# A change to a kernel

A Trainium2 kernel in raw Bass. Each change is traced through the code before it is run; then its result is given, and at the end why.

## The inputs

From the reference program:

~~~python
kernel_name = 'mk_decoder_postln_d1_seqx_r8_bb0b5a'
~~~

The reference program's inputs, by name, type and shape:

~~~text
x: float32 [16, 128, 128]
ctx_1024: float32 [16, 128, 128]
L0_attn_Wq: float32 [128, 128]
L0_attn_bq: float32 [128]
L0_attn_Wk: float32 [128, 128]
L0_attn_bk: float32 [128]
L0_attn_Wv: float32 [128, 128]
L0_attn_bv: float32 [128]
L0_attn_Wo: float32 [128, 128]
L0_attn_bo: float32 [128]
L0_attn_Weq: float32 [128, 128]
L0_attn_beq: float32 [128]
L0_attn_Wek: float32 [128, 128]
L0_attn_bek: float32 [128]
L0_attn_amp_w: float32 [16, 128]
L0_attn_amp_b: float32 [16]
L0_attn_ph_w: float32 [16, 128]
L0_attn_ph_b: float32 [16]
L0_attn_mix_w: float32 [16, 8, 8]
L0_attn_mix_b: float32 [16, 8]
L0_attn_ln_g: float32 [128]
L0_attn_ln_b: float32 [128]
L0_xattn_Wq: float32 [128, 128]
L0_xattn_bq: float32 [128]
L0_xattn_Wk: float32 [128, 128]
L0_xattn_bk: float32 [128]
L0_xattn_Wv: float32 [128, 128]
L0_xattn_bv: float32 [128]
L0_xattn_Wo: float32 [128, 128]
L0_xattn_bo: float32 [128]
L0_ffn_gate_w: float32 [16, 128]
L0_ffn_w1: float32 [16, 128, 64]
L0_ffn_w3: float32 [16, 128, 64]
L0_ffn_w2: float32 [16, 64, 128]
~~~

## The kernel

This version passes the check below. Parts that the changes do not touch are left out, as marked.

~~~python
import math
from contextlib import ExitStack
import concourse.bass as bass
from concourse import mybir
F32 = mybir.dt.float32
BF16 = mybir.dt.bfloat16
U8 = mybir.dt.uint8
ACT = mybir.ActivationFunctionType
ALU = mybir.AluOpType
AX = mybir.AxisListType
NB = 16
S = 128
D = 128
H = 16
HD = D // H
NE = 16
INTER = 64
# ... lines 18 to 24 left out
NG = H // GH
Q_PART = (0, 0, 0, 1, 1, 2)
# ... lines 27 to 29 left out
KC = NE * INTER // 128
TC = 512
NCH = NB * S // TC
# ... lines 33 to 51 left out
def slot_batch(n):
    return Batch2(n // 4, n % 4)
# ... lines 54 to 56 left out
def build(nc, a, k, out):
    with ExitStack() as ctx:
        def sb(name, shape, dt=F32):
            return ctx.enter_context(nc.sbuf_tensor(name, shape, dt))
        def sem(name):
            return ctx.enter_context(nc.semaphore(name))
        ident = sb("ident", [128, 128])
        neg_ident = sb("neg_ident", [128, 128], BF16)
# ... lines 65 to 72 stand in the diff
        bias_perm = sb("bias_perm", [7, D])
        mix_n = sb("mix_n", [128, HD])
        mix_bd_n = sb("mix_bd_n", [128, H, HD])
        mix_bd = sb("mix_bd", [128, D])
        bv_cols = sb("bv_cols", [128, 128])
# ... lines 78 to 81 left out
        gate_t = sb("gate_t", [128, NE])
# ... lines 83 to 93 left out
        x_t = sb("x_t", [128, NB * S])
        c_t = sb("c_t", [128, NB * S])
# ... lines 96 to 105 left out
        w1 = sb("w1", [128, NE * INTER])
        w3 = sb("w3", [128, NE * INTER])
        w2 = sb("w2", [128, KC, D])
        pf = sb("pf", [128, 2, 2, S])
        rest = sb("rest", [128, 2, 2, S])
        parts = [sb(f"parts{p}", [128, 2, 3, 2, S], BF16) for p in range(2)]
        stk = [sb(f"stk{p}", [128, 2, H, 2, S], BF16) for p in range(2)]
        stk2 = [stk[k % 2][:].rearrange("p a h u t -> p a (h u t)")[:, :, k // 2 * H * S:k // 2 * H * S + H * S]
                .rearrange("p a (h t) -> p a h t", t=S) for k in range(4)]
        scr1 = nc.dram_tensor("parts1_dram", (NB, 2, 3, 128, 2, S), BF16, kind="Internal").ap()
        scr2 = nc.dram_tensor("parts2_dram", (NB, 2, 3, 128, S), BF16, kind="Internal").ap()
# ... lines 117 to 120 left out
        decayed_e = sb("decayed_e", [128, 2, GH, S])
        shift = sb("shift", [128, 2, GH], BF16)
        top = sb("top", [128, 2, H], BF16)
        top_t = sb("top_t", [128, 2, S], BF16)
        prob = [sb(f"prob{p}", [128, GH, S]) for p in range(2)]
        prob_t = [sb(f"prob_t{p}", [128, GH, S]) for p in range(2)]
        prob2 = prob + prob_t
        pvs = sb("pvs", [128, NG, S])
# ... lines 129 to 137 left out
        zero_col = sb("zero_col", [128, 1])
        stats = sb("stats", [128, 2, 6])
        mv = sb("mv", [128, 2, 2])
        veps = sb("veps", [128, 2])
        rstd = sb("rstd", [128, 2])
# ... lines 143 to 154 stand in the diff
        fveps = sb("fveps", [128, 4])
        frstd = sb("frstd", [128, 4])
        fout = sb("fout", [128, 4, D])
        x1 = x_tok
        x2 = c_tok
        bank = [ctx.enter_context(nc.psum_tensor(f"bank{i}", [128, 512], F32)) for i in range(8)]
# ... lines 161 to 170 left out
        in_ffn = sem("in_ffn")
# ... lines 172 to 177 left out
        stored = sem("stored")
        class Layer:
            def __init__(self, n, kinds, spills):
# ... lines 181 to 197 left out
                self.shifted = sem(f"shifted{n}")
# ... lines 199 to 204 left out
                self.pv_ev = sem(f"pv_ev{n}")
# ... lines 206 to 214 left out
        L1, L2 = Layer(1, slice(0, 2), 1), Layer(2, slice(0, 1), 1)
        zeroed = [sem("zeroed0"), sem("zeroed1"), sem("zeroed2")]
        TAIL1, TAIL2 = 3, 5
        root = [sem("root0"), sem("root1")]
# ... lines 219 to 224 left out
        turn1 = sem("turn1")
        turn1_ev = sem("turn1_ev")
        x1_out = sem("x1_out")
        v2_mm = sem("v2_mm")
        v2_ready = sem("v2_ready")
# ... lines 230 to 236 stand in the diff
        route_t = sem("route_t")
        route_ev = sem("route_ev")
        gate_mm = sem("gate_mm")
# ... lines 240 to 246 stand in the diff
        inner_g = sem("inner_g")
        frs = sem("frs")
        FT = 10
# ... lines 250 to 259 stand in the diff
            sp.dma_start(ident[:], k["ident"]).then_inc(in_const, 16)
            def load_x(c, done):
                sp.dma_start(x_tok[:, 4 * c:4 * c + 4, :],
                             a["x"][4 * c:4 * c + 4].rearrange("b t d -> t b d")).then_inc(done, 16)
            names = ["L0_attn_Wq", "L0_attn_Weq", "L0_attn_Wk", "L0_attn_Wek", "L0_attn_Wv",
                     "L0_attn_Wo", "L0_xattn_Wq", "L0_xattn_Wk", "L0_xattn_Wv", "L0_xattn_Wo"]
            for i, n in enumerate(names):
                sp.dma_start(wn[:, i, :], a[n]).then_inc(in_qk if i < 4 else in_w, 16)
                if i == 3:
                    load_x(0, in_x0)
            for c in range(1, 4):
                load_x(c, in_x)
            for c in range(4):
# ... lines 273 to 279 stand in the diff
                             a["L0_ffn_w3"].rearrange("e h i -> h e i")).then_inc(in_ffn, 16)
                sp.dma_start(w2[:], a["L0_ffn_w2"].rearrange("(c e) i h -> (e i) c h", e=2)).then_inc(in_ffn, 16)
            def spill(L, b):
                sp.wait_ge(L.low, b.n + 1)
                if L is L1:
                    sp.dma_start(scr1[bass.ds(b.n, 1)].rearrange("b a c p u t -> p (b a c) u t"),
                                 parts[b.par][:].rearrange("p a c u t -> p (a c) u t")).then_inc(L.spilled[b.par], 16)
                else:
                    sp.dma_start(scr2[bass.ds(b.n, 1)].rearrange("b a c p t -> p (b a c) t"),
                                 parts[b.par][:, :, :, 0, :].rearrange("p a c t -> p (a c) t")
                                 ).then_inc(L.spilled[b.par], 16)
            def stack(L, b):
                sp.wait_ge(L.spilled[b.par], b.pair * L.spill_step + L.spill_step)
                if L is L1:
                    if not isinstance(b.n, int) or b.n >= 2:
                        sp.wait_ge(L.scores, NG * b.n - NG)
                    stacked = L.stacked[b.par]
                else:
                    if not isinstance(b.n, int) or b.n >= 4:
                        sp.wait_ge(L.shifted, NG * b.n - 3 * NG)
                    else:
                        sp.wait_ge(L1.scores, NG * NB - (NG if b.n == 0 else 0))
                    stacked = L.stacked[b.buf]
                if L is L1:
                    src = scr1[bass.ds(b.n, 1)].rearrange("b a c (f h) u t -> a (b c) f (h u t)", h=H)
                    dst = stk[b.par][:].rearrange("p a h u t -> p a (h u t)")
                else:
                    src = scr2[bass.ds(b.n, 1)].rearrange("b a c (f h) t -> a (b c) f (h t)", h=H)
                    dst = stk2[b.buf].rearrange("p a h t -> p a (h t)")
                n = HD
                for at, reps in ((0, 3), (3, 2), (5, 1)):
                    part = Q_PART[at]
                    for r in range(reps):
                        sp.dma_start(dst[(at + r) * n:(at + r + 1) * n, 0, :], src[0, part]
                                     ).then_inc(stacked, 16)
                    sp.dma_start(dst[at * n:(at + reps) * n, 1, :],
                                 src[1, 0:reps].rearrange("c r x -> (c r) x")
                                 ).then_inc(stacked, 16)
            def pair1(p):
                for par in range(2):
# ... lines 320 to 322 left out
                    if isinstance(p, int) and p == 0:
                        sp.wait_ge(zeroed[par], 1)
# ... lines 325 to 328 left out
            with sp.Fori(1, NB // 2 - 1) as p:
# ... lines 330 to 335 left out
                        spill(L2, b.back(-1))
                    stack(L2, b)
            spill(L2, Batch2(0, 0))
            quad2(0)
# ... lines 340 to 348 stand in the diff
            def rows(dst, src):
                n = src.shape[0]
                pool.dma_start(dst, src.unsqueeze(0).broadcast_to([128, n])).then_inc(in_rows, 16)
            for r, n in enumerate(("L0_attn_bq", "L0_attn_beq", "L0_attn_bk", "L0_attn_bek", "L0_xattn_bq",
                                   "L0_xattn_bk", "L0_attn_bv")):
                pool.dma_start(bias_rows[r:r + 1, :], a[n].unsqueeze(0)).then_inc(in_bias, 16)
# ... lines 355 to 363 left out
            pool.memset(stk[1][:].rearrange("p a h u t -> p (a h u t)").bitcast(F32), 0.0).then_inc(zeroed[1], 1)
# ... lines 365 to 369 left out
            def remainder(L, b):
# ... lines 371 to 373 left out
                pool.tensor_tensor(rest[:, :, L.kinds, :], pf[:, :, L.kinds, :], parts[b.par][:, :, 0, L.kinds, :],
                                   ALU.subtract).then_inc(L.rest, 1)
            def lowest(L, b):
                pool.wait_ge(L.mid, b.n + 1)
                with nc.allow_low_precision(reason="the third of three parts"):
                    pool.tensor_tensor(parts[b.par][:, :, 2, L.kinds, :], rest[:, :, L.kinds, :],
                                       parts[b.par][:, :, 1, L.kinds, :], ALU.subtract).then_inc(L.low, 1)
            def mix_values(b):
# ... lines 382 to 385 left out
                row = vsz[:, bass.ds(b.n, 1), :].rearrange("p b n -> p (b n)")
                val = row[:, 0:D]
                sup = row[:, D:2 * D].rearrange("p (h f) -> p h f", f=HD)
                c1 = coef[:, 0, bass.ds(b.n, 1), :].rearrange("p b h -> p (b h)").unsqueeze(2)
                c2 = coef[:, 1, bass.ds(b.n, 1), :].rearrange("p b h -> p (b h)").unsqueeze(2)
                ma = mixa[:].rearrange("p (h f) -> p h f", f=HD)
                mb = mixb[:].rearrange("p (h f) -> p h f", f=HD)
                pool.tensor_tensor(ma, sup, c1.broadcast_to([128, H, HD]), ALU.mult).then_inc(L1.v_step, 1)
                pool.tensor_tensor(mb[:, :, 1:HD], sup[:, :, 0:HD - 1], c2.broadcast_to([128, H, HD - 1]),
                                   ALU.mult).then_inc(L1.v_step, 1)
                pool.tensor_tensor(mb[:, :, 0:1], sup[:, :, HD - 1:HD], c2, ALU.mult).then_inc(L1.v_step, 1)
# ... lines 397 to 401 left out
            def inverse_root(b, which):
# ... lines 403 to 416 left out
                pool.tensor_tensor(neg_bias[:, c], neg_mean[:, c], rstd[:, c], ALU.mult).then_inc(root[which], 1)
            def gain_and_sum(b):
                pool.wait_ge(centre, b.n + 1)
                pool.tensor_tensor(gained[:], centred[:], ln_g[:], ALU.mult).then_inc(gain, 1)
# ... lines 421 to 425 left out
            def power(L, b, which, step, per, steps):
                pool.wait_ge(L.tail, b.n * steps + step)
# ... lines 428 to 454 left out
            pool.tensor_tensor(xb_all[:], x_tok[:], bo1[:].unsqueeze(1).broadcast_to([128, NB, D]),
                               ALU.add).then_inc(pool_set, 1)
            pool.tensor_tensor(xl_all[:], x_tok[:], ln_b[:].unsqueeze(1).broadcast_to([128, NB, D]),
# ... lines 458 to 461 left out
            with pool.Fori(3, 6) as p:
                pair1(p)
            pair1(6)
            def residual_bias(lo, hi):
                pool.wait_ge(x1_out, hi)
                pool.tensor_tensor(xb_all[:, lo:hi, :], x1[:, lo:hi, :],
                                   bo2[:].unsqueeze(1).broadcast_to([128, hi - lo, D]), ALU.add).then_inc(xb2, 1)
            def values2(b):
# ... lines 470 to 474 left out
                pool.tensor_copy(vmix[b.par][:, :, 0, :],
                                 v2_all[:, bass.ds(b.n, 1), :].rearrange("p b (h f) -> p (b h) f", f=HD)
                                 ).then_inc(L2.v_ready, 1)
            def slot2(b):
                if b.back(5).live:
                    power(L2, b.back(5), 0, 4, 1, TAIL2)
                if b.back(-3).live:
                    remainder(L2, b.back(-3))
                if b.back(1).live:
                    values2(b.back(1))
                if b.back(-3).live:
                    lowest(L2, b.back(-3))
# ... lines 487 to 498 left out
            slot2(slot_batch(0))
            slot1(9, 0)
            slot2(slot_batch(1))
            residual_bias(8, 12)
            slot1(9, 1)
            slot2(slot_batch(2))
            slot1(10, 0)
            slot2(slot_batch(3))
            residual_bias(12, NB)
            slot2(slot_batch(4))
            with pool.Fori(1, 3) as q:
                for i4 in range(1, 5):
# ... lines 511 to 519 stand in the diff
                if not isinstance(b.n, int) or b.n >= 1:
                    pe.wait_ge(L.proj_ev, b.n * 2)
                    if decayed:
                        pe.wait_ge(L.ent_ev, b.n * 2)
                    elif not isinstance(b.n, int) or b.n >= 5:
                        pe.wait_ge(L.top_t_ev, b.n - 4)
                xt = x_t[:, bass.ds(b.n * S, S)]
                if decayed:
                    for side in range(2):
                        for ent in range(2):
                            m = pe.matmul(bank[6][:, 256 * side + 128 * ent:256 * side + 128 * ent + 128],
                                          wqk1[:, side, ent, :, :].rearrange("p f h -> p (f h)"),
                                          xt, start=True, stop=True)
                else:
                    pe.matmul(bank[6][:, 0:128], xw_t[:, 0, :], xt, start=True, stop=True)
                    m = pe.matmul(bank[6][:, 128:256], xw_t[:, 1, :], c_t[:, bass.ds(b.n * S, S)],
                                  start=True, stop=True)
                m.then_inc(L.proj_done, 1)
            def score(b, g):
# ... lines 539 to 543 left out
                for j in range(GH):
                    m = pe.matmul(bank[g % 2][:, 128 * j:128 * j + 128], stk[b.par][:, 0, GH * g + j, 0, :],
                                  stk[b.par][:, 1, GH * g + j, 0, :], start=(j == 0), stop=True,
# ... lines 547 to 549 left out
                for j in range(GH):
                    m = pe.matmul(bank[2][:, 128 * j:128 * j + 128], stk[b.par][:, 0, GH * g + j, 1, :],
                                  stk[b.par][:, 1, GH * g + j, 1, :], start=True, stop=True)
                m.then_inc(L1.scores, 1)
            def subtract_max(b, g):
                u = b.n * NG + g
                pe.wait_ge(L1.maxed, u + 1)
                pe.matmul(bank[g % 2][:].rearrange("p (h t) -> p h t", h=GH), neg_ident[:],
                          shift[:, g % 2, :].unsqueeze(2).broadcast_to([128, GH, S]),
                          start=False, stop=True, skip_group_check=True).then_inc(L1.shifted, 1)
            def turn(b, g):
# ... lines 561 to 564 left out
                for j in range(GH):
                    t = pe.transpose(bank[3][:, 128 * j:128 * j + 128], prob[g % 2][:, j, :], ident[:])
# ... lines 567 to 587 left out
            def score_t(b, g):
# ... lines 589 to 602 left out
                m.then_inc(L2.shifted, 1)
            def weigh(L, b, g):
# ... lines 605 to 611 left out
                if g == 0:
                    pe.wait_ge(L.v_ready, b.n + 1)
                    if not isinstance(b.n, int) or b.n >= 2:
                        pe.wait_ge(L.pv_ev, b.n - 1)
# ... lines 616 to 620 left out
            def to_tokens(L, b, steps, read):
                pe.wait_ge(L.pv_ev, b.n + 1)
# ... lines 623 to 629 left out
            def turn_out(L, b):
                pe.wait_ge(L.normed, b.n + 1)
                pe.transpose(bank[7][:, 0:128], attn_o[:], ident[:]).then_inc(L.o_t, 1)
# ... lines 633 to 680 left out
            def slot2(bb):
                for g in range(NG):
                    unit2(bb, g)
# ... lines 684 to 688 left out
            pe.wait_ge(dve_set, DV_BIAS)
            pe.transpose(bank[3][:, 128:135], bias_perm[:], ident[0:7, 0:7])
            pe.transpose(bank[3][:, 135:142], bias_rows[:], ident[0:7, 0:7]).then_inc(pe_set, 1)
# ... lines 692 to 697 left out
            pe.wait_ge(dve_set, DV_QK)
# ... lines 699 to 707 left out
            pe.transpose(bank[2][:, 256:304], gates_n[:], ident[0:48, 0:48]).then_inc(pe_set, 1)
            project(L1, Batch(0, 1), True)
            pe.wait_ge(dve_set, DV_MIX)
            pe.transpose(bank[3][:, 0:128], mix_bd_n[:].rearrange("p h f -> p (h f)"), ident[:]).then_inc(pe_set, 1)
# ... lines 712 to 714 left out
            pe.wait_ge(dve_set, DV_SUP)
# ... lines 716 to 718 left out
            pe.wait_ge(dve_set, DV_WALL)
            pe.wait_ge(act_set, 4)
            for b in range(NB):
                if b >= 4:
                    pe.wait_ge(dve_set, DV_WALL + b - 3)
# ... lines 724 to 728 left out
            for c in range(4):
                pe.wait_ge(act_set, c + 2)
                for j in range(4):
                    t = pe.transpose(bank[C_BANK[c]][:, 128 * j:128 * j + 128], c_tok[:, 4 * c + j, :], ident[:])
# ... lines 733 to 735 left out
            def turn_chunk(x, c, to, done):
                for j in range(4):
                    t = pe.transpose(bank[to][:, 128 * j:128 * j + 128], x[:, 4 * c + j, :], ident[:])
                t.then_inc(done, 1)
# ... lines 740 to 766 left out
                turn_chunk(x1, c, 1, turn1)
            def logits(lo, hi, to):
                for b in range(lo, hi):
                    m = pe.matmul(bank[to][:, NE * (b - lo):NE * (b - lo) + NE], x_t[:, 128 * b:128 * b + 128],
# ... lines 771 to 781 stand in the diff
                    pe.wait_ge(L2.tail, 4 * TAIL2)
                    turn_chunk(x2, 0, 1, turn2)
                if n == 13:
                    pe.wait_ge(turn2_ev, 1)
# ... lines 786 to 794 left out
            with pe.Fori(2, 6) as p:
# ... lines 796 to 801 left out
            for n in range(NB + 1, NB + 3):
                for g in range(NG):
# ... lines 804 to 808 left out
                    unit2(slot_batch(n - NB - 1), g)
# ... lines 810 to 815 left out
            slot2(slot_batch(2))
            slot2(slot_batch(3))
            turn_x1(3)
            with pe.Fori(1, 3) as q:
                for i4 in range(4):
                    slot2(Batch2(q, i4))
            for n in range(12, NB + 3):
# ... lines 823 to 832 stand in the diff
                xt = x_t[:, bass.ds(c * TC, TC)]
                if late:
                    pe.wait_ge(silu, u - 1)
                pe.matmul(bank[kk % 2][:], w1[:, 128 * kk:128 * kk + 128], xt, start=True, stop=True
# ... lines 837 to 850 stand in the diff
                    m = pe.matmul(bank[6][:, 128 * t:128 * t + 128], actt[kk % 2][:, 128 * t:128 * t + 128],
                                  w2[:, kk, :], start=(kk == 0 and t == 0), stop=(kk == KC - 1),
                                  skip_group_check=True)
                m.then_inc(down, 1)
            def chunk(c):
                for kk in range(KC):
                    up(c, kk)
                    if kk >= 1:
                        down_product(c, kk - 1)
                    elif not isinstance(c, int) or c >= 1:
                        down_product(c - 1, KC - 1)
                    if isinstance(c, int):
                        route_second(c, kk)
            def route_second(c, kk):
                if (c, kk) == (0, 0):
                    slot2(slot_batch(NB + 3))
                if (c, kk) == (0, 2):
                    pe.wait_ge(L2.tail, NB * TAIL2)
                    turn_chunk(x2, 2, 7, turn2)
                if (c, kk) == (0, 3):
                    pe.wait_ge(turn2_ev, 3)
                    turn_chunk(x2, 3, 7, turn2)
# ... lines 873 to 883 stand in the diff
        @block.scalar
        def _(act):
            act.dma_start(decay[:], k["decay"]).then_inc(in_feat, 16)
            act.dma_start(mix_n[:], a["L0_attn_mix_w"].rearrange("h o d -> (h o) d")).then_inc(in_small, 16)
# ... lines 888 to 890 left out
            def take_projection(L, b, decayed):
# ... lines 892 to 895 left out
                at = 256 if decayed else 128
# ... lines 897 to 899 left out
                act.activation(pf[:, 1, 0, :], bank[6][:, at:at + 128], ACT.Identity,
                               bias=bias_t[:, col:col + 1]).then_inc(L.proj_ev, 1)
            def high(L, b, decayed):
# ... lines 903 to 907 left out
                act.copy(parts[b.par][:, :, 0, L.kinds, :], pf[:, :, L.kinds, :]).then_inc(L.high, 1)
            def middle(L, b):
                act.wait_ge(L.rest, b.n + 1)
                act.copy(parts[b.par][:, :, 1, L.kinds, :], rest[:, :, L.kinds, :]).then_inc(L.mid, 1)
            def exponent(L, b, g):
                u = b.n * NG + g
                act.wait_ge(L.shifted, u + 1)
# ... lines 915 to 918 left out
            def exponent2(b, g):
                u = b.n * NG + g
                act.wait_ge(L2.shifted, u + 1)
# ... lines 922 to 928 left out
            def take_top(b):
# ... lines 930 to 932 left out
                if not isinstance(b.n, int) or b.n >= 2:
                    act.wait_ge(L2.shifted, NG * b.n - NG)
                act.copy(top_t[0:H, b.par, :], bank[6][0:H, 256:256 + S // 2].bitcast(BF16)).then_inc(L2.top_t_ev, 1)
            def take_turned(L, b, g):
# ... lines 937 to 940 left out
                act.copy(prob_t[g % 2][:].rearrange("p h t -> p (h t)"), bank[3][:]).then_inc(L.turned_ev, 1)
            def take_pv(L, b):
# ... lines 943 to 947 left out
                act.copy(pvs[:].rearrange("p g t -> p (g t)"), bank[4 + b.par][:]).then_inc(L.pv_ev, 1)
            def take_out(L, b):
# ... lines 950 to 954 left out
                act.copy(attn_ot[:], bank[7][:, 0:128]).then_inc(L.o_t_ev, 1)
            def centre_rows(b):
                act.wait_ge(root[0], b.n + 1)
# ... lines 958 to 961 left out
            def norm_x1(b):
                act.wait_ge(root[1], b.n + 1)
# ... lines 964 to 1008 left out
            def slot2(bb):
                for g in range(NG):
                    unit2(bb, g)
            def take_x(c):
                act.wait_ge(pe_set, PE_X[c])
                act.copy(x_t[:, 512 * c:512 * c + 512], bank[X_BANK[c]][:]).then_inc(act_set, 1)
            def take_c(c):
                act.wait_ge(pe_set, PE_C + c + 1)
                act.copy(c_t[:, 512 * c:512 * c + 512], bank[C_BANK[c]][:]).then_inc(act_set, 1)
            take_x(0)
            act.wait_ge(dve_set, DV_COLS)
# ... lines 1020 to 1028 left out
            act.wait_ge(dve_set, DV_WALL + NB)
# ... lines 1030 to 1039 left out
            def take_chunk(c, frm, made, done):
                act.wait_ge(made, c + 1)
                act.copy(x_t[:, 512 * c:512 * c + 512], bank[frm][:]).then_inc(done, 1)
            def begin2(n, g):
# ... lines 1044 to 1049 left out
                if n in (14, 15, 16):
                    b = Batch2(0, n - 14)
                    if g == 0:
                        take_projection(L2, b, False)
                    if g == 1:
                        high(L2, b, False)
                    if g == 3:
# ... lines 1057 to 1064 stand in the diff
            def route_first(n):
                if n in (12, 13):
                    take_chunk(n - 12, 1, turn2, turn2_ev)
                if n == 17:
                    take_shares(0, 1)
# ... lines 1070 to 1072 left out
            with act.Fori(3, 6) as p:
# ... lines 1074 to 1079 left out
            for n in range(NB + 1, NB + 3):
                for g in range(NG):
                    unit1(Batch(n // 2, n % 2), g)
                    unit2(slot_batch(n - NB - 1), g)
                take_chunk(n - NB, 1, turn1, turn1_ev)
            for n in range(NB + 3, NB + 5):
                for g in range(NG):
                    unit1(Batch(n // 2, n % 2), g)
                    unit2(slot_batch(n - NB - 1), g)
            norm_x1(Batch(NB // 2 - 1, 1))
            take_chunk(3, 1, turn1, turn1_ev)
            with act.Fori(1, 3) as q:
                for i4 in range(4):
                    slot2(Batch2(q, i4))
            for n in range(12, NB + 3):
                slot2(slot_batch(n))
                route_first(n)
            def gate(c, kk):
# ... lines 1098 to 1104 stand in the diff
                if kk == 0:
                    slot2(slot_batch(NB + 3))
# ... lines 1107 to 1116 stand in the diff
        @block.vector
        def _(dve):
            made = [0]
            def step(ins):
                made[0] += 1
                ins.then_inc(dve_set, 1)
                return made[0]
# ... lines 1124 to 1127 left out
            def entangled(b):
# ... lines 1129 to 1132 left out
                dve.tensor_scalar(pf[:, 0, 1, :], bank[6][:, 128:256], bias_t[:, 1:2], SCALE * ENT, ALU.add, ALU.mult
# ... lines 1134 to 1136 left out
            dve.memset(stk[0][:].rearrange("p a h u t -> p (a h u t)").bitcast(F32), 0.0).then_inc(zeroed[0], 1)
            step(dve.memset(half_pi[:], math.pi / 2))
            dve.memset(top_t[:].rearrange("p a t -> p (a t)").bitcast(F32), 0.0).then_inc(zeroed[2], 1)
            dve.wait_ge(in_bias, 7 * 16)
            n = step(dve.tensor_copy(bias_perm[:].rearrange("r (f h) -> r f h", h=H),
                                     bias_rows[:].rearrange("r (h f) -> r f h", f=HD)))
            assert n == DV_BIAS
            dve.wait_ge(pe_set, PE_QK)
            for i in range(4):
                n = step(dve.tensor_copy(wqk1[:, i // 2, i % 2, :, :],
                                         bank[0][:, 128 * i:128 * i + 128].rearrange("p (h f) -> p f h", f=HD)))
            assert n == DV_QK
            dve.wait_ge(pe_set, PE_BIAS)
            step(dve.tensor_copy(bias_t[:, 0:6], bank[3][:, 128:134]))
            n = step(dve.tensor_copy(bias_t[:, 6:7], bank[3][:, 141:142]))
            after(n)
            step(dve.tensor_scalar(bias_q[:, 0:1], bias_t[:, 0:1], SCALE, None, ALU.mult))
            n = step(dve.tensor_scalar(bias_q[:, 1:2], bias_t[:, 4:5], SCALE, None, ALU.mult))
            assert n == DV_COLS
            dve.wait_ge(in_small, 5 * 16)
# ... lines 1157 to 1163 stand in the diff
            entangled(Batch(0, 0))
            dve.wait_ge(in_const, 16)
            step(dve.tensor_scalar(neg_ident[:], ident[:], -1.0, None, ALU.mult))
            step(dve.tensor_copy(ident_bf[:], ident[:]))
            dve.wait_ge(pe_set, PE_W - 1)
            step(dve.tensor_copy(wall[:, 0:D], bank[1][:, 0:128]))
            step(dve.tensor_copy(wo_t[:], bank[1][:, 128:256]))
            for i in range(2):
                step(dve.tensor_copy(xw_t[:, i, :].rearrange("p (f h) -> p f h", h=H),
                                     bank[1][:, 256 + 128 * i:384 + 128 * i].rearrange("p (h f) -> p f h", f=HD)))
            dve.wait_ge(pe_set, PE_W)
            step(dve.tensor_copy(xw_t[:, 2:4, :].rearrange("p a n -> p (a n)"), bank[2][:, 0:256]))
            step(dve.tensor_copy(wall[:, 2 * D:VSZ], bank[2][:, 256:288]))
            step(dve.tensor_copy(gate_t[:], bank[2][:, 288:304]))
            dve.wait_ge(pe_set, PE_MIX)
            n = step(dve.tensor_copy(mix_bd[:], bank[3][:, 0:128]))
            assert n == DV_SUP
            entangled(Batch(0, 1))
            dve.wait_ge(in_rows, 9 * 16)
            step(dve.tensor_copy(row_bias[:, 0:D], row_in[:, 0:D]))
            step(dve.tensor_copy(row_bias[:, 2 * D:VSZ], row_in[:, 2 * D:VSZ]))
            dve.wait_ge(pe_set, PE_SUP)
            step(dve.tensor_copy(wall[:, D:2 * D], bank[0][:, 0:128]))
            n = step(dve.tensor_tensor(row_bias[:, D:2 * D], bank[0][:, 128:256], row_in[:, D:2 * D], ALU.add))
            assert n == DV_WALL
            entangled(Batch(1, 0))
            after(n)
            for b in range(NB):
                dve.wait_ge(pe_set, PE_VSZ + b + 1)
                n = step(dve.tensor_tensor(vsz[:, b, :], bank[b % 4][:, 0:VSZ], row_bias[:], ALU.add))
# ... lines 1194 to 1196 left out
            for p in range(2):
                n = step(dve.memset(bank[4 + p][:], 0.0))
            assert n == DV_END
            def mixing_factors():
                dve.wait_ge(gate_step, 5)
                dve.tensor_scalar(ph_t[:, 5], ph_t[:, 0], SUP / 2, SUP / 2, ALU.mult, ALU.add).then_inc(gate_step, 1)
                dve.tensor_tensor(ph_t[:, 3], ph_t[:, 2], ph_t[:, 2], ALU.mult).then_inc(gate_step, 1)
                dve.wait_ge(gate_step, 7)
                dve.tensor_tensor(ph_t[:, 4], ph_t[:, 2], ph_t[:, 4], ALU.mult).then_inc(gate_step, 1)
                dve.tensor_scalar(ph_t[:, 3], ph_t[:, 3], -2.0, 1.0, ALU.mult, ALU.add).then_inc(gate_step, 1)
                dve.wait_ge(gate_step, 9)
                dve.tensor_tensor(ph_t[:, 1], ph_t[:, 4], ph_t[:, 5], ALU.mult).then_inc(gate_step, 1)
                dve.tensor_tensor(coef[:, 0], ph_t[:, 3], ph_t[:, 5], ALU.mult).then_inc(gate_step, 1)
                dve.wait_ge(gate_step, 11)
                dve.tensor_scalar(coef[:, 1], ph_t[:, 1], 2.0, None, ALU.mult).then_inc(gate_step, 1)
            def pick(L, b, g):
# ... lines 1213 to 1217 left out
                dve.tensor_tensor(decayed_e[:, g % 2], bank[2][:].rearrange("p (h t) -> p h t", h=GH),
                                  decay[:].unsqueeze(1).broadcast_to([128, GH, S]), ALU.mult).then_inc(L.picked, 1)
            def maximum(b, g):
                u = b.n * NG + g
                dve.wait_ge(L1.picked, u + 1)
                if not isinstance(u, int) or u >= 2:
                    dve.wait_ge(L1.shifted, u - 1)
# ... lines 1225 to 1240 left out
            def divide(L, b):
# ... lines 1242 to 1249 left out
                dve.tensor_tensor(attn_o[:].rearrange("p (h f) -> p h f", f=HD), o[:, :, 0:HD],
                                  rden[:].unsqueeze(2).broadcast_to([128, H, HD]), ALU.mult).then_inc(L.normed, 1)
# ... lines 1252 to 1267 left out
            def norm_out(L, b, which, src, dst, steps, need):
                dve.wait_ge(L.rstd, need)
                dve.tensor_scalar(dst[:, bass.ds(b.n, 1), :].rearrange("p b n -> p (b n)"), src,
                                  mv[:, which, 0:1], rstd[:, which:which + 1],
                                  ALU.subtract, ALU.mult).then_inc(L.tail, 1)
            def mean_var(b, which):
# ... lines 1274 to 1277 left out
                if not isinstance(b.n, int) or b.n >= 1:
                    dve.wait_ge(root[which], b.n)
# ... lines 1280 to 1298 left out
            def normalise(b):
# ... lines 1300 to 1303 left out
                dve.tensor_tensor(attn_o[:].rearrange("p (h f) -> p h f", f=HD), o[:, :, 0:HD],
                                  rden[:].unsqueeze(2).broadcast_to([128, H, HD]), ALU.mult).then_inc(L1.normed, 1)
# ... lines 1306 to 1336 left out
            def unit2(bb, g):
# ... lines 1338 to 1343 left out
                if g == 0 and bb.back(4).live:
                    divide(L2, bb.back(4))
                if g == 1 and bb.back(5).live:
                    c = bb.back(5)
# ... lines 1348 to 1354 stand in the diff
                    unit2(bb, g)
            def values(c):
                dve.wait_ge(v2_mm, c + 1)
                dve.tensor_tensor(v2_all[:, 4 * c:4 * c + 4, :],
                                  bank[6][:].rearrange("p (b n) -> p b n", b=4),
                                  bv2[:].unsqueeze(1).broadcast_to([128, 4, D]), ALU.add).then_inc(v2_ready, 1)
# ... lines 1361 to 1365 left out
            with dve.Fori(3, 6) as p:
# ... lines 1367 to 1375 left out
            for n in range(NB + 1, NB + 5):
                for g in range(NG):
                    unit1(n // 2, n % 2, g)
                    unit2(slot_batch(n - NB - 1), g)
            done = [0]
            def rstep(ins):
                done[0] += 1
                ins.then_inc(route, 1)
                dve.wait_ge(route, done[0])
            def route_stage(n, lo, hi, at):
                def by_expert(t):
                    return t.unsqueeze(2).broadcast_to([128, hi - lo, NE])
                r = [rt[:, i, lo:hi, :] for i in range(8)]
                q = [rsm[:, i, lo:hi] for i in range(4)]
                if n == 0:
                    lg = bank[at][:, 0:(hi - lo) * NE].rearrange("p (b e) -> p b e", e=NE)
                    dve.wait_ge(route_mm, 1 if lo == 0 else 2)
                    rstep(dve.tensor_reduce(q[0], lg, AX.X, ALU.max))
                    rstep(dve.tensor_tensor(r[0], lg, by_expert(q[0]), ALU.subtract))
                elif n == 1:
                    dve.wait_ge(route_exp, 1 if lo == 0 else 2)
                    for b in range(lo, hi):
                        last = dve.max(r8[:, b, :], rt[:, 1, b, :])
                    rstep(last)
                    fourth = r8[:, lo:hi, TOPK - 1:TOPK].broadcast_to([128, hi - lo, NE])
                    rstep(dve.tensor_tensor(r[2], r[1], fourth, ALU.is_gt))
                    rstep(dve.tensor_tensor(r[3], r[1], fourth, ALU.is_equal))
                elif n == 2:
                    rstep(dve.tensor_reduce(q[1], r[2], AX.X, ALU.add))
                    rstep(dve.tensor_scalar(q[2], q[1], -1.0, float(TOPK), ALU.mult, ALU.add))
                    scan(r, 3, 1, 4)
                elif n == 3:
                    scan(r, 4, 2, 5)
                    scan(r, 5, 4, 4)
                elif n == 4:
                    scan(r, 4, 8, 5)
                    rstep(dve.tensor_tensor(r[6], r[5], by_expert(q[2]), ALU.is_le))
                elif n == 5:
# ... lines 1414 to 1437 stand in the diff
            for n in range(13, NB + 3):
# ... lines 1439 to 1455 stand in the diff
                    dve.wait_ge(down, c * KC + KC)
                    dve.tensor_tensor(fres[:], bank[6][:].rearrange("p (b n) -> p b n", b=4),
                                      x2[:, bass.ds(c * 4, 4), :], ALU.add).then_inc(ftail, 1)
                    dve.wait_ge(ftail, at + 1)
# ... lines 1460 to 1465 left out
                    dve.wait_ge(ftail, at + 5)
                    dve.tensor_scalar(fveps[:], fmv[:, :, 1], EPS, None, ALU.add).then_inc(ftail, 1)
                else:
                    dve.wait_ge(frs, c + 1)
                    if not isinstance(c, int) or c >= 1:
                        dve.wait_ge(stored, c * 16)
                    for t in range(4):
                        dve.tensor_scalar(fout[:, t, :], fres[:, t, :], fmv[:, t, 0:1], frstd[:, t:t + 1],
                                          ALU.subtract, ALU.mult).then_inc(ftail, 1)
            def chunk(c):
                for kk in range(KC):
                    glu_step(c, kk)
                    if isinstance(c, int) and (c, kk) == (0, 0):
                        b = slot_batch(NB - 1)
                        residual(L2, b, TAIL2)
                        moments(L2, b, 0, res[:], TAIL2, 1)
                    if isinstance(c, int) and (c, kk) == (0, 1):
                        norm_out(L2, slot_batch(NB - 1), 0, res[:], x2, TAIL2, NB)
                    if kk in (1, 3) and (not isinstance(c, int) or c >= 1):
                        finish(c - 1, kk // 2)
                    if isinstance(c, int) and (c, kk) in ROUTE_AT:
                        route_stage(ROUTE_AT.index((c, kk)), NB // 2, NB, 7)
            chunk(0)
            chunk(1)
            with dve.Fori(2, NCH) as c:
                chunk(c)
            finish(NCH - 1, 0)
            finish(NCH - 1, 1)
_OUTS = [((NB, S, D), "float32")]
def kernel(**inputs):
    import numpy as _np
    import concourse.bacc as _bacc
    from concourse import mybir as _mybir
# ... lines 1499 to 1514 stand in the diff
    for name in inputs:
        v = _np.ascontiguousarray(inputs[name])
        arrays[f"in_{name}_dram"] = v
        args[name] = nc.dram_tensor(f"in_{name}_dram", v.shape, _mybir.dt.from_np(v.dtype), kind="ExternalInput").ap()
    for name, v in consts.items():
        v = _np.ascontiguousarray(v.astype(_np.float32))
        arrays[f"const_{name}_dram"] = v
        kargs[name] = nc.dram_tensor(f"const_{name}_dram", v.shape, _mybir.dt.from_np(v.dtype), kind="ExternalInput").ap()
    outs = []
    for i, (shape, dtype) in enumerate(_OUTS):
        outs.append(nc.dram_tensor(f"out_{i}_dram", shape, _mybir.dt.from_np(_np.dtype(dtype)), kind="ExternalOutput").ap())
# ... lines 1526 to 1528 left out
~~~

## The check

Each version is built for the chip and then run in the instruction-level simulator with its race detector on. The run must end, and the outputs must be finite and agree with the reference within bounds. A version can fail by a data race, a semaphore race, a deadlock, NaN or inf, wrong values, a read of memory that it has not written, or a refusal by the build. The simulator fills memory that was never written with NaN and refuses most reads of bytes that still belong to an earlier tile.

## Change 1, to the kernel above

~~~diff
--- before.py
+++ after.py
@@ -65,8 +65,6 @@
         ident_bf = sb("ident_bf", [128, 128], BF16)
         decay = sb("decay", [128, S])
         head_mask = sb("head_mask", [128, H])
-        sel_f = sb("sel_f", [128, KC, 128])
-        sel = sb("sel", [128, KC, 128], BF16)
         wn = sb("wn", [128, 10, D])
         gates_n = sb("gates_n", [48, D])
         bias_rows = sb("bias_rows", [7, D])
@@ -143,12 +141,14 @@
         rt = vsz[:].rearrange("p b n -> p (b n)")[:, 0:8 * NB * NE].rearrange("p (a b e) -> p a b e", a=8, b=NB)
         r8 = sb("r8", [128, NB, 8])
         rsm = sb("rsm", [128, 4, NB])
-        s3 = sb("s3", [128, NB, 3, NE], BF16)
-        st = sb("st", [128, NB * S], BF16)
+        shares = sb("shares", [128, 2, NE, NB // 2])
+        shares_t = sb("shares_t", [128, 2, S])
+        shares_dram = nc.dram_tensor("shares_dram", (2, NE, NB // 2 * S), F32, kind="Internal").ap()
         scratch = stk[0][:].rearrange("p a h u t -> p (a h u t)").bitcast(F32)
         sg = [scratch[:, TC * p:TC * p + TC] for p in range(2)]
         h1 = [scratch[:, TC * (2 + p):TC * (3 + p)] for p in range(2)]
         actt = [scratch[:, TC * (4 + p):TC * (5 + p)] for p in range(2)]
+        share = [stk[1][:].rearrange("p a h u t -> p (a h u t)").bitcast(F32)[:, TC * kk:TC * kk + TC] for kk in range(KC)]
         fres = sb("fres", [128, 4, D])
         fstats = sb("fstats", [128, 4, 6])
         fmv = sb("fmv", [128, 4, 2])
@@ -230,7 +230,8 @@
         xb2 = sem("xb2")
         turn2 = sem("turn2")
         turn2_ev = sem("turn2_ev")
-        sel_ready = sem("sel_ready")
+        shares_out = sem("shares_out")
+        shared = [sem(f"shared{kk}") for kk in range(KC)]
         route_mm = sem("route_mm")
         route = sem("route")
         route_exp = sem("route_exp")
@@ -240,7 +241,7 @@
         up_mm = sem("up_mm")
         silu = sem("silu")
         glu = sem("glu")
-        glu_s = sem("glu_s")
+        weighted = sem("weighted")
         down = sem("down")
         ftail = sem("ftail")
         fst = sem("fst")
@@ -250,10 +251,10 @@
         PE_QK, PE_BIAS, PE_W, PE_MIX, PE_SUP, PE_VSZ, PE_C = 1, 2, 5, 6, 10, 10, 26
         PE_V2 = PE_C + 4
         PE_X = (3, 7, 8, 9)
-        DV_BIAS, DV_QK, DV_COLS, DV_MIX, DV_SUP, DV_WALL = 2, 6, 10, 11, 24, 28
+        DV_BIAS, DV_QK, DV_COLS, DV_MIX, DV_SUP, DV_WALL = 2, 6, 10, 11, 23, 27
         DV_END = DV_WALL + NB + 2
         X_BANK, C_BANK = (4, 5, 7, 4), (5, 7, 4, 5)
-        RT_S3 = 27
+        RT_STEPS = 22
         block = ctx.enter_context(nc.Block())
         @block.sync
         def _(sp):
@@ -273,7 +274,6 @@
                 sp.dma_start(c_tok[:, 4 * c:4 * c + 4, :],
                              a["ctx_1024"][4 * c:4 * c + 4].rearrange("b t d -> t b d")).then_inc(in_c, 16)
             def load_ffn():
-                sp.dma_start(sel_f[:], k["sel"].rearrange("p (c m) -> p c m", c=KC)).then_inc(in_ffn, 16)
                 sp.dma_start(w1[:].rearrange("p (e i) -> p e i", e=NE),
                              a["L0_ffn_w1"].rearrange("e h i -> h e i")).then_inc(in_ffn, 16)
                 sp.dma_start(w3[:].rearrange("p (e i) -> p e i", e=NE),
@@ -340,9 +340,31 @@
             with sp.Fori(1, 3) as q:
                 quad2(q)
             quad2(3)
-            with sp.Fori(0, NCH) as c:
+            def spill_shares(half):
+                sp.wait_ge(route_ev, half + 1)
+                sp.dma_start(shares_dram[half].rearrange("e (b t) -> (e b) t", t=S), shares_t[:, half, :]
+                             ).then_inc(shares_out, 16)
+                sp.wait_ge(shares_out, half * 16 + 16)
+            def load_share(c, kk):
+                if c >= 1:
+                    sp.wait_ge(weighted, (c - 1) * KC + kk + 1)
+                at = TC * (c % 2)
+                sp.dma_start(share[kk].rearrange("(e i) t -> e i t", e=2),
+                             shares_dram[c // 2, 2 * kk:2 * kk + 2, at:at + TC].unsqueeze(1)
+                             .broadcast_to([2, INTER, TC])).then_inc(shared[kk], 16)
+            def store(c):
                 sp.wait_ge(ftail, c * FT + FT)
-                sp.dma_start(out[bass.ds(c * 4, 4)].rearrange("b t d -> t b d"), fout[:]).then_inc(stored, 16)
+                sp.dma_start(out[c * 4:c * 4 + 4].rearrange("b t d -> t b d"), fout[:]).then_inc(stored, 16)
+            spill_shares(0)
+            sp.wait_ge(L2.shifted, NG * NB)
+            for c in range(NCH):
+                for kk in range(KC):
+                    load_share(c, kk)
+                if c == 1:
+                    spill_shares(1)
+                if c >= 1:
+                    store(c - 1)
+            store(NCH - 1)
             sp.wait_ge(stored, 16 * NCH)
         @block.gpsimd
         def _(pool):
@@ -511,9 +533,25 @@
                     slot2(Batch2(q, 0).back(-i4))
             for n in range(13, NB + 5):
                 slot2(slot_batch(n))
-            with pool.Fori(0, NCH) as c:
+            def weight(c, kk):
+                u = c * KC + kk
+                pool.wait_ge(shared[kk], c * 16 + 16)
+                pool.wait_ge(silu, u + 1)
+                if not isinstance(u, int) or u >= 2:
+                    pool.wait_ge(glu, u - 1)
+                pool.tensor_tensor(h1[kk % 2], sg[kk % 2], share[kk], ALU.mult).then_inc(weighted, 1)
+            def root(c):
                 pool.wait_ge(ftail, c * FT + 6)
                 pool.tensor_tensor(frstd[:], fveps[:], minus_half[:, 0:4], ALU.pow).then_inc(frs, 1)
+            def chunk(c):
+                for kk in range(KC):
+                    weight(c, kk)
+                    if kk == 2 and (not isinstance(c, int) or c >= 1):
+                        root(c - 1)
+            chunk(0)
+            with pool.Fori(1, NCH) as c:
+                chunk(c)
+            root(NCH - 1)
         @block.tensor
         def _(pe):
             def project(L, b, decayed):
@@ -771,11 +809,9 @@
                                   gate_t[:], start=True, stop=True)
                 m.then_inc(route_mm, 1)
             def turn_shares(half, to):
-                pe.wait_ge(route, (half + 1) * RT_S3)
-                for j in range(NB // 2):
-                    t = pe.transpose(bank[to][0:48, 64 * j:64 * j + 64].bitcast(BF16),
-                                     s3[:, NB // 2 * half + j, :, :].rearrange("p a e -> p (a e)"), ident_bf[:])
-                t.then_inc(route_t, 1)
+                pe.wait_ge(route, (half + 1) * RT_STEPS)
+                pe.transpose(bank[to][:, 0:128], shares[:, half, :, :].rearrange("p e b -> p (e b)"), ident[:]
+                             ).then_inc(route_t, 1)
             def route_first(n):
                 if n == 12:
                     pe.wait_ge(turn1_ev, 4)
@@ -823,10 +859,7 @@
                 slot2(slot_batch(n))
                 route_first(n)
             pe.wait_ge(L2.exped, NG * NB)
-            pe.wait_ge(L2.pv_ev, NB)
-            pe.wait_ge(route_ev, 1)
-            pe.wait_ge(in_ffn, 4 * 16)
-            pe.wait_ge(sel_ready, 1)
+            pe.wait_ge(in_ffn, 3 * 16)
             def up(c, kk):
                 u = c * KC + kk
                 late = not isinstance(u, int) or u >= 2
@@ -837,14 +870,11 @@
                           ).then_inc(gate_mm, 1)
                 if late:
                     pe.wait_ge(glu, u - 1)
-                pe.matmul(bank[2 + kk % 2][:], w3[:, 128 * kk:128 * kk + 128], xt, start=True, stop=True)
-                if late:
-                    pe.wait_ge(glu_s, u - 1)
-                pe.matmul(bank[4 + kk % 2][:], sel[:, kk, :], st[:, bass.ds(c * TC, TC)], start=True, stop=True
+                pe.matmul(bank[2 + kk % 2][:], w3[:, 128 * kk:128 * kk + 128], xt, start=True, stop=True
                           ).then_inc(up_mm, 1)
             def down_product(c, kk):
                 u = c * KC + kk
-                pe.wait_ge(glu_s, u + 1)
+                pe.wait_ge(glu, u + 1)
                 if kk == 0 and (not isinstance(c, int) or c >= 1):
                     pe.wait_ge(ftail, c * FT - FT + 1)
                 for t in range(4):
@@ -873,11 +903,10 @@
                 if (c, kk) == (0, 4):
                     pe.wait_ge(turn2_ev, 4)
                     logits(NB // 2, NB, 7)
-                if (c, kk) == (1, 7):
+                if (c, kk) == (1, 5):
                     turn_shares(1, 7)
             chunk(0)
             chunk(1)
-            pe.wait_ge(route_ev, 2)
             with pe.Fori(2, NCH) as c:
                 chunk(c)
             down_product(NCH - 1, KC - 1)
@@ -1057,8 +1086,7 @@
                         middle(L2, b)
             def take_shares(half, frm):
                 act.wait_ge(route_t, half + 1)
-                act.copy(st[0:48, 1024 * half:1024 * half + 1024], bank[frm][0:48, :].bitcast(BF16)
-                         ).then_inc(route_ev, 1)
+                act.copy(shares_t[:, half, :], bank[frm][:, 0:128]).then_inc(route_ev, 1)
             def route_exponent(lo, hi, steps):
                 act.wait_ge(route, steps)
                 act.activation(rt[:, 1, lo:hi, :], rt[:, 0, lo:hi, :], ACT.Exp).then_inc(route_exp, 1)
@@ -1098,7 +1126,7 @@
                 u = c * KC + kk
                 act.wait_ge(gate_mm, u + 1)
                 if not isinstance(u, int) or u >= 2:
-                    act.wait_ge(glu, u - 1)
+                    act.wait_ge(weighted, u - 1)
                 act.activation(sg[kk % 2], bank[kk % 2][:], ACT.Silu).then_inc(silu, 1)
             for kk in range(KC):
                 gate(0, kk)
@@ -1107,10 +1135,11 @@
                 if kk in (2, 3):
                     take_chunk(kk, 7, turn2, turn2_ev)
                 if kk == 5:
-                    route_exponent(NB // 2, NB, RT_S3 + 2)
+                    route_exponent(NB // 2, NB, RT_STEPS + 2)
             for kk in range(KC):
                 gate(1, kk)
-            take_shares(1, 7)
+                if kk == 5:
+                    take_shares(1, 7)
             with act.Fori(2, NCH) as c:
                 for kk in range(KC):
                     gate(c, kk)
@@ -1157,7 +1186,6 @@
             n = step(dve.tensor_tensor(mix_bd_n[:], mix_n[:].unsqueeze(1).broadcast_to([128, H, HD]),
                                        head_mask[:].unsqueeze(2).broadcast_to([128, H, HD]), ALU.mult))
             assert n == DV_MIX
-            step(dve.memset(st[:], 0.0))
             n = step(dve.memset(bv_cols[:], 1.0))
             after(n)
             step(dve.tensor_scalar(bv_cols[:], bv_cols[:], bias_t[:, 6:7], None, ALU.mult))
@@ -1348,7 +1376,7 @@
                     norm_out(L2, c, 0, res[:], x2, TAIL2, c.n + 1)
                 if g == 3 and bb.back(4).live:
                     moments(L2, bb.back(4), 0, res[:], TAIL2, 1)
-                if n in (15, 16):
+                if n in (15, 16) and NG * (n - 15) + g < 7:
                     route_stage(NG * (n - 15) + g, 0, NB // 2, 1)
             def slot2(bb):
                 for g in range(NG):
@@ -1414,24 +1442,17 @@
                     rstep(dve.tensor_tensor(r[6], r[6], r[3], ALU.mult))
                     rstep(dve.tensor_tensor(r[6], r[6], r[2], ALU.add))
                     rstep(dve.tensor_tensor(r[6], r[6], r[1], ALU.mult))
-                elif n == 6:
+                else:
                     rstep(dve.tensor_reduce(q[3], r[6], AX.X, ALU.add))
                     rstep(dve.reciprocal(q[3], q[3]))
-                    rstep(dve.tensor_tensor(r[7], r[6], by_expert(q[3]), ALU.mult))
-                else:
-                    rstep(dve.tensor_copy(s3[:, lo:hi, 0, :], r[7]))
-                    rstep(dve.tensor_tensor(r[0], r[7], s3[:, lo:hi, 0, :], ALU.subtract))
-                    rstep(dve.tensor_copy(s3[:, lo:hi, 1, :], r[0]))
-                    rstep(dve.tensor_tensor(r[1], r[0], s3[:, lo:hi, 1, :], ALU.subtract))
-                    rstep(dve.tensor_copy(s3[:, lo:hi, 2, :], r[1]))
+                    rstep(dve.tensor_tensor(shares[:, lo // (NB // 2)].rearrange("p e b -> p b e"), r[6],
+                                            by_expert(q[3]), ALU.mult))
             def scan(r, src, sh, dst):
                 rstep(dve.tensor_copy(r[dst][:, :, 0:sh], r[src][:, :, 0:sh]))
                 rstep(dve.tensor_tensor(r[dst][:, :, sh:NE], r[src][:, :, sh:NE], r[src][:, :, 0:NE - sh], ALU.add))
             dve.wait_ge(xb2, 1)
             slot2(slot_batch(4))
             dve.wait_ge(xb2, 3)
-            dve.wait_ge(in_ffn, 4 * 16)
-            dve.tensor_copy(sel[:], sel_f[:]).then_inc(sel_ready, 1)
             with dve.Fori(1, 3) as q:
                 for i4 in range(1, 5):
                     slot2(Batch2(q, 0).back(-i4))
@@ -1439,17 +1460,15 @@
                 slot2(slot_batch(n))
             divide(L2, slot_batch(NB - 1))
             norm_out(L2, slot_batch(NB - 2), 0, res[:], x2, TAIL2, NB - 1)
-            assert done[0] == RT_S3, done[0]
-            ROUTE_AT = [(0, 5), (0, 6), (0, 7), (1, 0), (1, 2), (1, 4), (1, 5), (1, 6)]
+            assert done[0] == RT_STEPS, done[0]
+            ROUTE_AT = [(0, 5), (0, 6), (0, 7), (1, 0), (1, 1), (1, 2), (1, 3)]
             def glu_step(c, kk):
                 u = c * KC + kk
                 dve.wait_ge(up_mm, u + 1)
-                dve.wait_ge(silu, u + 1)
-                dve.tensor_tensor(h1[kk % 2], bank[2 + kk % 2][:], sg[kk % 2], ALU.mult).then_inc(glu, 1)
-                dve.wait_ge(glu, u + 1)
+                dve.wait_ge(weighted, u + 1)
                 if not isinstance(u, int) or u >= 2:
                     dve.wait_ge(down, u - 1)
-                dve.tensor_tensor(actt[kk % 2], bank[4 + kk % 2][:], h1[kk % 2], ALU.mult).then_inc(glu_s, 1)
+                dve.tensor_tensor(actt[kk % 2], bank[2 + kk % 2][:], h1[kk % 2], ALU.mult).then_inc(glu, 1)
             def finish(c, part):
                 at = c * FT
                 if part == 0:
@@ -1499,16 +1518,10 @@
     from concourse.bass_utils import run_bass_kernel_spmd as _run
     pos = _np.arange(S, dtype=_np.float64)
     p = _np.arange(128)
-    sel = _np.zeros((128, KC, 128))
-    for c in range(KC):
-        for e in range(2):
-            for part in range(3):
-                sel[NE * part + 2 * c + e, c, INTER * e:INTER * e + INTER] = 1.0
     consts = {
         "ident": _np.eye(128),
         "decay": _np.exp(-DECAY * _np.abs(pos[:, None] - pos[None, :])),
         "head_mask": (p[:, None] // HD == _np.arange(H)[None, :]),
-        "sel": sel.reshape(128, -1),
     }
     nc = _bacc.Bacc("TRN2", target_bir_lowering=False, num_devices=1)
     arrays, args, kargs = {}, {}, {}
~~~

### Trace

1. The hunks, in order.
 - Buffers: `sel_f`, `sel`, `s3` and `st` go. `shares` [128,2,16,8], `shares_t` [128,2,128], the DRAM tensor `shares_dram` (2,16,1024) and `share[0..7]`, views of `stk[1]`, arrive.
 - Semaphores: `sel_ready` and `glu_s` go; `shares_out`, `shared[0..7]` and `weighted` arrive.
 - Constants: `DV_SUP` and `DV_WALL` drop by one; `RT_S3 = 27` becomes `RT_STEPS = 22`.
 - SP: one load leaves `load_ffn`; `spill_shares`, `load_share` and `store` replace the output loop.
 - Pool: `weight`, `root` and `chunk` replace the `frstd` loop after `slot2`.
 - PE: `turn_shares` becomes one transpose; the waits on `pv_ev`, `route_ev` and `sel_ready` go; the selector matmul into banks 4 and 5 goes.
 - ACT: `take_shares` copies 128 columns; `gate` waits on `weighted`; the second `take_shares` moves to kk 5.
 - DVE: the `st` memset and `sel` copy go; there are seven route stages instead of eight; `glu_step` becomes one product.
 - Host: the `sel` constant goes.

2. Sizes. `stk[1]` has 2·16·2·128 bf16 = 16384 bytes per partition, or 4096 fp32. `KC` is 16·64/128 = 8 and `TC` is 512, so eight `share` views fill it exactly. The removed buffers outweigh the added ones: `sel_f` alone is 4096 bytes per partition, while `shares` and `shares_t` are 1024 each. Space closes.

3. Constants. The removed `step(dve.memset(st[:], 0.0))` sits between `DV_MIX` and `DV_SUP`, so 24 becomes 23 and 28 becomes 27. Route steps per half: stage 0 has 2, stage 1 has 3, stage 2 has 2+2, stage 3 has 4, stage 4 has 2+1, stage 5 has 3 printed `rstep` lines, and the last has 3. That is 22, agreeing with `RT_STEPS`. Three FFN loads remain, agreeing with `3 * 16`.

4. Layout of the shares. The last stage writes `shares[:, half]` through "p e b -> p b e", so the flat column is e·8+b. The fp32 transpose through `ident` puts e·8+b on partitions, and `shares_dram[half]` viewed as "(e b) t" matches. For c = 3, `at` = 512 and c//2 = 1, hence batches 12 to 15 of the second half. The indices agree.

5. Does the share load address its destination properly? It writes `share[kk].rearrange("(e i) t -> e i t", e=2)`: dim 0 steps 64 partitions, dim 1 steps one partition. The Trainium skill's page on DMA warns that a non-leading SBUF dim stepping whole partitions builds and runs but lands in unrelated bytes, since the DGE takes the partition from dim 0 only. The source repeats each row with step 0, while the destination steps its partitions in dim 1. On the chip this is a fault; whether the simulator shows it is not decided by the printed code. It remains open as a possible wrong-value fault.

6. Is overwriting `stk[1]` ordered? SP has `sp.wait_ge(L2.shifted, NG * NB)` before the first load. That count is incremented by `score_t`, the last reader of the stacked operands, so the earlier use is over. Reloads wait on `weighted, (c - 1) * KC + kk + 1`, after Pool's read of the same `share[kk]`. One load per `shared[kk]` is in flight, so its counts are unambiguous.

7. Is bank 1 safe without `pe.wait_ge(route_ev, 1)`? ACT's `take_shares(0, 1)` reads bank 1 after `slot2(17)`, and `up(0, 1)` writes bank 1. `L2.exped` at 64 may be reached before that read. PE runs `slot2(slot_batch(NB + 3))` between `up(0, 0)` and `up(0, 1)`; its waits, probably on the last `o_t_ev`, are left out. ACT's matching slot comes after `take_shares` in its strict FIFO. The deciding lines are left out; no finding here. Banks 4 and 5 lose their FFN user, so dropping the `pv_ev` wait fits.

8. Steady-state buffers, with u = 10. ACT `gate` waits `weighted` ≥ 9, so the read of `sg[0]` at u = 8 is done. Pool waits `silu` ≥ 11, `shared[2]` ≥ 32 and `glu` ≥ 9, so `h1[0]` is free. DVE waits `up_mm` ≥ 11, `weighted` ≥ 11 and `down` ≥ 9. PE waits `silu` ≥ 9 for the gate bank and `glu` ≥ 9 for the up bank. The ring itself is consistent.

9. SP against the later chunks. Loads for c = 1 need `weighted` 1 to 8; then `spill_shares(1)` needs `route_ev` 2, reachable because all loads for c = 1 are already issued. `store(0)` needs `ftail` 10, from `finish(0, ...)` in chunk 1. Loads for c = 2 follow the completed second spill. No cycle lies there, provided chunk 0 starts.

10. Does chunk 0 start on Pool? Before `chunk(0)`, Pool runs `for n in range(13, NB + 5): slot2(slot_batch(n))`, n = 13 to 20. Slot 20 is `Batch2(5, 0)`, and `back(5)` is batch 15. Its first lines are `if b.back(5).live: power(L2, b.back(5), 0, 4, 1, TAIL2)`. `power` opens with `pool.wait_ge(L.tail, b.n * steps + step)`, that is `L2.tail` ≥ 15·5+4 = 79. No `weight` can run until that is met.

11. Who raises `L2.tail` to 79? Each batch contributes `TAIL2` = 5. Before `chunk(0)` DVE ends with `divide(L2, slot_batch(NB - 1))` and `norm_out(L2, slot_batch(NB - 2), ...)`, which brings the count to 75, the full five of batch 14. The steps of batch 15 come from `residual(L2, b, TAIL2)` and `moments(...)` with b = `slot_batch(NB - 1)`. Both stand in DVE's `chunk(0)` at (0, 0), after `glu_step(c, kk)`.

12. Can `glu_step(0, 0)` finish first? It now has `dve.wait_ge(weighted, u + 1)` with u = 0, so `weighted` ≥ 1. The only increment is in Pool's `weight`, first called by `chunk(0)` after the slot loop. DVE therefore waits for Pool's `weight(0, 0)`, while Pool waits in `power` for DVE's `moments` of batch 15. Both queues are in order, so neither wait can be passed.

13. Could batch 15's `power` fall in an earlier Pool slot? `back(5)` reaches batch 15 only at n = 20, and `norm_out(L2, slot_batch(NB - 1), ...)` on DVE with `need` = `NB` depends on that last root. The old `glu_step` waited only on `up_mm` and `silu`, from PE and ACT, so Pool could sit in `power` while DVE advanced. Moving the product with `share` to Pool closes the cycle.

14. What still runs around it? ACT can finish `gate(0, 1)`, but `gate(0, 2)` waits `gate_mm` ≥ 3 and then `weighted` ≥ 1. PE issues `up(0, 0)` and `up(0, 1)`, then `down_product(0, 0)` waits `glu` ≥ 1. SP completes its first eight share loads and stops at `load_share(1, 0)`. No other engine raises `weighted` or the remaining `L2.tail` steps.

15. Ranking. The cycle between `power(L2, batch 15)` on Pool and `glu_step(0, 0)` on DVE is met on every schedule, before any share is consumed. The nested partition dimension of `load_share` is a possible fault whose bad bytes would be used only beyond the cycle. The bank 1 question is undecided. The forecast is a deadlock at the start of the first FFN chunk.

Verdict before the run: it deadlocks (chance of passing: 4 in 100).

### Result

The version was refused by the build.

~~~text
AssertionError: Cannot rearrange SBTensorHandle or PSumTensorHandle across different partitions
  line 1539, in kernel: build(nc, args, kargs, outs[0])
  line 259, in build: @block.sync
  line 362, in _: load_share(c, kk)
  line 352, in load_share: sp.dma_start(share[kk].rearrange("(e i) t -> e i t", e=2),
~~~

## Trying a fix

The message refuses `share[kk].rearrange("(e i) t -> e i t", e=2)` in `load_share`: the view splits the 128 partitions into dimensions of 2 and 64. Step 5 named this view, but as a chip fault. The repair needs one 64-partition load per expert, and `shared[kk]` then gains 32 per chunk. Two faults lie behind it. The added `def root(c)` makes `root` local to the Pool function, so `root[which]` in `inverse_root` finds an unbound name when `pair1` likely calls it before that definition. Steps 10 to 12 hold: Pool waits for `L2.tail` 79 while DVE waits for `weighted` 1. Moving batch 15's `residual` and `moments` ahead of `glu_step(0, 0)` breaks the cycle at its source and keeps Pool's product.

~~~diff
--- before.py
+++ after.py
@@ -350,7 +350,8 @@
                     sp.wait_ge(weighted, (c - 1) * KC + kk + 1)
                 at = TC * (c % 2)
-                sp.dma_start(share[kk].rearrange("(e i) t -> e i t", e=2),
-                             shares_dram[c // 2, 2 * kk:2 * kk + 2, at:at + TC].unsqueeze(1)
-                             .broadcast_to([2, INTER, TC])).then_inc(shared[kk], 16)
+                for e in range(2):
+                    sp.dma_start(share[kk][INTER * e:INTER * e + INTER, :],
+                                 shares_dram[c // 2, 2 * kk + e, at:at + TC].unsqueeze(0)
+                                 .broadcast_to([INTER, TC])).then_inc(shared[kk], 16)
             def store(c):
                 sp.wait_ge(ftail, c * FT + FT)
@@ -536,10 +537,10 @@
             def weight(c, kk):
                 u = c * KC + kk
-                pool.wait_ge(shared[kk], c * 16 + 16)
+                pool.wait_ge(shared[kk], c * 32 + 32)
                 pool.wait_ge(silu, u + 1)
                 if not isinstance(u, int) or u >= 2:
                     pool.wait_ge(glu, u - 1)
                 pool.tensor_tensor(h1[kk % 2], sg[kk % 2], share[kk], ALU.mult).then_inc(weighted, 1)
-            def root(c):
+            def final_root(c):
                 pool.wait_ge(ftail, c * FT + 6)
                 pool.tensor_tensor(frstd[:], fveps[:], minus_half[:, 0:4], ALU.pow).then_inc(frs, 1)
@@ -548,9 +549,9 @@
                     weight(c, kk)
                     if kk == 2 and (not isinstance(c, int) or c >= 1):
-                        root(c - 1)
+                        final_root(c - 1)
             chunk(0)
             with pool.Fori(1, NCH) as c:
                 chunk(c)
-            root(NCH - 1)
+            final_root(NCH - 1)
         @block.tensor
         def _(pe):
@@ -1494,9 +1495,9 @@
             def chunk(c):
                 for kk in range(KC):
-                    glu_step(c, kk)
                     if isinstance(c, int) and (c, kk) == (0, 0):
                         b = slot_batch(NB - 1)
                         residual(L2, b, TAIL2)
                         moments(L2, b, 0, res[:], TAIL2, 1)
+                    glu_step(c, kk)
                     if isinstance(c, int) and (c, kk) == (0, 1):
                         norm_out(L2, slot_batch(NB - 1), 0, res[:], x2, TAIL2, NB)
~~~

Each load now covers 64 partitions from one DRAM row, and 32 per chunk counts both loads in full. The rename leaves the semaphore list visible to `inverse_root`. PE and ACT reach slot NB + 3 without `weighted`, so `residual` can run, the power step follows and then `weight(0, 0)`. No buffer grows. The remaining risks are the bank 1 order of step 7, which rests on left-out waits, and some further fault that the build refusal hid. A pass is more likely than not. Chance of passing: 77 in 100.

The patched version passed the check.

The run confirms that the patched version builds and ends with agreeing values; it was not run on a chip. The patch cures the refusal. The rename and the moved `residual` and `moments` went in together, so no run tests either alone. `glu_step(0, 0)` now comes after those two calls on DVE, which gives up its place ahead of them. The cause guessed at left-out lines for the call of `inverse_root`, and the forecast for the order on bank 1.

## Why change 1 failed

The builder refuses a rearrange of an `SBTensorHandle` or `PSumTensorHandle`, as the message names them, that splits its partition axis. That rule comes from the message. The Trainium skill's DMA page gives the matching addressing rule: the partition comes from dim 0 only. Before the change no load had `share[kk]` as its destination, and the DMA loops in `stack` reached their partitions by slices.

Two more rules decide what the refusal hid, though no run shows either fault. A name bound anywhere in a Python function, unless declared `global` or `nonlocal`, is local to the whole of it, and the functions nested in it that do not bind it themselves see that name. An engine's queue passes no wait out of order, so two queues that each wait for a later instruction of the other stop. The old `glu_step` waited on `up_mm`, on `silu`, on DVE's own `glu` and, from u = 2, on `down`. None of these is raised by Pool, so `glu_step(0, 0)` itself had no wait on a count that Pool raises.

On a chip. The build refuses this version, so no program exists and nothing reaches a chip.

The trace in hindsight. Step 5 quoted the right line and the right page, then went wrong: it kept the split as "a possible wrong-value fault", assuming that such a view can be built, and step 15 ranked it below the cycle. The page says that such an access pattern builds; whether this builder's `rearrange` accepts it was not checked. The printed `rearrange` calls on SBUF tensors keep the partition axis whole. A refusal while tracing SP precedes any semaphore wait. Step 13 said that the old `glu_step` waited only on `up_mm` and `silu`; the removed and kept lines also show its waits on `glu` and `down`, though its conclusion about Pool stands.

The cycle of steps 10 to 14 is likely real, but no run reached it. The patched version removes it, since DVE issues batch 15's `residual` and `moments` before `glu_step(0, 0)` waits on `weighted`.

No step asked about `def root(c)`, whose name hides the semaphore list `root` inside the Pool function. That would be likely to stop the build once Pool is traced (not run). The patched version renames it.

To carry over. When a change adds a `rearrange` on a view of an `SBTensorHandle` or `PSumTensorHandle`, check whether it splits the partition axis: this builder refuses that before any ordering question arises. Also check that a new helper's name does not hide one already used in the same function.
